# A change to a kernel

A Trainium2 kernel in raw Bass. Each change is traced through the code before it is run; then its result is given, and at the end why.

## The inputs

From the reference program:

~~~python
kernel_name = 'mk_xattn_ffn_d1_seqx_r2_c2380f'
_drawn_inputs = setup_inputs
def setup_inputs(seed: int=0):
    np.random.seed(seed)
    _w = jnp.asarray
    def _rec_inputs():
        import jax
        import jax.numpy as jnp
        _rk = jax.random.key(seed)
        x = -0.0003929 + 0.9999 * jax.random.normal(jax.random.fold_in(_rk, 1), (8, 512, 2048), jnp.float32)
        _lenS = 512 - jax.random.randint(jax.random.fold_in(_rk, 7), (8,), 0, max(1, 512 // 4) + 1, jnp.int32)
        _lenS2 = 512 - jax.random.randint(jax.random.fold_in(_rk, 8), (8,), 0, max(1, 512 // 4) + 1, jnp.int32)
        _ctx_4096P = jax.random.normal(jax.random.fold_in(_rk, 11), (8, 16, 2048), jnp.float32)
        _ctx_4096c = jax.random.dirichlet(jax.random.fold_in(_rk, 511), 0.3 * jnp.ones((16,), jnp.float32), (8, 512))
        _ctx_4096t = jnp.einsum('bsk,bkd->bsd', _ctx_4096c, _ctx_4096P)
        _ctx_4096t = _ctx_4096t * jax.lax.rsqrt(jnp.mean(jnp.square(_ctx_4096t)) + 1e-12) * 0.953939
        ctx_4096 = 2.81802e-05 + 1.00001 * (_ctx_4096t + 0.3 * jax.random.normal(jax.random.fold_in(_rk, 611), (8, 512, 2048), jnp.float32))
        return (x, ctx_4096)
    x, ctx_4096 = _rec_inputs()
    def _L0_xattn_setup():
        import jax, jax.numpy as jnp
        import numpy as np
        EMB_DIM = 256
        HEADS = 8
        key = jax.random.key(seed)
        kq, kk, kv = jax.random.split(key, 3)
        B, C, N = (8, EMB_DIM, 2048)
        q = jax.random.normal(kq, (B, C, N), dtype=jnp.float32)
        k = jax.random.normal(kk, (B, C, N), dtype=jnp.float32)
        v = jax.random.normal(kv, (B, C, N), dtype=jnp.float32)
        return {'q': q, 'k': k, 'v': v}
    _L0_xattn_all = _L0_xattn_setup()
    _L0_xattn_in = {k: v for k, v in _L0_xattn_all.items() if k in ()}
    del _L0_xattn_all
    def _L0_ffn_setup():
        import jax, jax.numpy as jnp
        import numpy as np
        LORA_SCALE = 16.0 / jnp.sqrt(16.0)
        TOP_K = 2
        key = jax.random.key(seed)
        k1, k2, k3, k4 = jax.random.split(key, 4)
        B_, S, D, O, E, R = (4, 1024, 2048, 2048, 4, 16)
        x = jax.random.normal(k1, (B_, S, D), dtype=jnp.float32)
        router_w = jax.random.normal(k2, (E, D), dtype=jnp.float32) * 0.02
        A = jax.random.normal(k3, (E, R, D), dtype=jnp.float32) * 0.02
        B = jax.random.normal(k4, (O,), dtype=jnp.float32)
        B = jax.random.normal(k4, (E, O, R), dtype=jnp.float32) * 0.02
        return {'x': x, 'router_w': router_w, 'A': A, 'B': B}
    _L0_ffn_all = _L0_ffn_setup()
    _L0_ffn_in = {k: v for k, v in _L0_ffn_all.items() if k in ('router_w', 'A', 'B')}
    del _L0_ffn_all
    return {'x': x, 'ctx_4096': ctx_4096, 'L0_ffn_router_w': _L0_ffn_in['router_w'], 'L0_ffn_A': _L0_ffn_in['A'], 'L0_ffn_B': _L0_ffn_in['B']}
def setup_inputs(seed=0):
    import zlib
    import numpy as np
    out = dict(_drawn_inputs(seed))
    spreads = {}
    factors = {}
    for name, (base, spread) in spreads.items():
        noise = np.random.default_rng([zlib.crc32(name.encode()), seed]).standard_normal(out[name].shape)
        drawn = base * np.exp(spread * noise) if base else spread * noise
        out[name] = jnp.asarray(drawn.astype(out[name].dtype))
    for name, factor in factors.items():
        out[name] = (out[name] * factor).astype(out[name].dtype)
    return out
~~~

## The kernel

This version passes the check below.

~~~python
from contextlib import ExitStack
import concourse.bass as bass
from concourse import mybir
P = 128
ALU = mybir.AluOpType
ACT = mybir.ActivationFunctionType
AX = mybir.AxisListType
F32 = mybir.dt.float32
F32R = mybir.dt.float32r
BF16 = mybir.dt.bfloat16
EPS = 1e-5
LORA_SCALE = 4.0
RING = 4
G = 4
CH = 4
DH = 64
class Tile:
    def __init__(self, turn, c):
        self.turn, self.c = turn, c
    def __add__(self, n):
        return Tile(self.turn, self.c + n)
    def __sub__(self, n):
        return Tile(self.turn, self.c - n)
    def count(self, per_tile, more=0):
        return self.turn * (4 * per_tile) + (self.c * per_tile + more)
    def uses(self, by=1):
        return self.turn * by + (self.c // RING) * by
    @property
    def slot(self):
        return self.c % RING
    @property
    def par(self):
        return self.c % 2
    def live(self, tiles):
        return not isinstance(self.turn, int) or 0 <= 4 * self.turn + self.c < tiles
def after(eng, sem, value):
    if not isinstance(value, int) or value > 0:
        eng.wait_ge(sem, value)
def run_slots(nc, eng, first, last, loop_first, loop_last, body):
    turns = (loop_last - loop_first + 1) // 4
    for s in range(first, loop_first):
        body(Tile(0, s))
    with eng.Fori(0, turns) as turn:
        for j in range(4):
            body(Tile(turn, loop_first + j))
    for s in range(loop_first + 4 * turns, last + 1):
        body(Tile(0, s))
def xattn_lora_moe_kernel(nc, x, ctx_in, router_w, A, B, out):
    NB, C, N = x.shape
    E, R, _ = A.shape
    ER = E * R
    NT = NB * C // P
    NCH = N // P
    W = N // G
    NQ = 96
    assert NCH == G * CH and ER == 64 and ER + E <= NQ and W == 512 and P == 2 * DH
    x_rows = x.rearrange("b c n -> (b c) n")
    ctx_rows = ctx_in.rearrange("b c n -> (b c) n")
    out_rows = out.rearrange("b c n -> (b c) n")
    with ExitStack() as stack:
        def sb(name, shape, dt=F32):
            return stack.enter_context(nc.sbuf_tensor(name, shape, dt))
        def bank(name, shape=(P, 512)):
            return stack.enter_context(nc.psum_tensor(name, list(shape), F32))
        def sem(name):
            return stack.enter_context(nc.semaphore(name))
        ctx_sb = sb("ctx_sb", [P, RING, N])
        x_sb = sb("x_sb", [P, RING, N])
        x1_sb = sb("x1_sb", [P, RING, N])
        q_sb = sb("q_sb", [P, 2, N])
        vT = sb("vT", [P, 2, CH, P + 2])
        ekT = sb("ekT", [P, 2, CH, P])
        attnT = sb("attnT", [P, 2, CH, P])
        x1T = sb("x1T", [P, 2, CH, P])
        kv_bd = sb("kv_bd", [P, 2, 2 * (DH + 1)])
        rden = sb("rden", [P, 2, CH])
        junk = sb("junk", [P, 2, W], BF16)
        kmax_parts = sb("kmax_parts", [P, RING, G])
        kmax = sb("kmax", [P, RING])
        bn_parts = sb("bn_parts", [P, RING, G, 6])
        bn_out = sb("bn_out", [P, RING, 2])
        var1e = sb("var1e", [P, RING])
        rstd1 = sb("rstd1", [P, RING])
        nbias1 = sb("nbias1", [P, RING])
        rz = sb("rz", [P, RING])
        x1_sums = sb("x1_sums", [P, RING, G])
        x1_sum = sb("x1_sum", [P, RING])
        negmean2 = sb("negmean2", [P, RING])
        x1_sq = sb("x1_sq", [P, RING, G])
        var2 = sb("var2", [P, RING])
        var2e = sb("var2e", [P, RING])
        rstd2 = sb("rstd2", [P, RING])
        cen = sb("cen", [P, NQ])
        lmax = sb("lmax", [P, 1])
        lbias = sb("lbias", [P, 1])
        beats = sb("beats", [P, E, 2 * E])
        beats_m = sb("beats_m", [P, E, 2 * E])
        rank = sb("rank", [P, E])
        gexp = sb("gexp", [P, E])
        gsel = sb("gsel", [P, E])
        gsum = sb("gsum", [P, 1])
        grec = sb("grec", [P, 1])
        cen_scaled = sb("cen_scaled", [P, ER])
        mid = sb("mid", [P, ER])
        mid_hl = sb("mid_hl", [P, 2, ER], F32R)
        midT = sb("midT", [P, P], F32R)
        ident = sb("ident", [P, P])
        minus_half = sb("minus_half", [P, 1])
        ones = sb("ones", [P, P])
        order_mask = sb("order_mask", [P, E, 2 * E])
        w_rows = sb("w_rows", [NQ, N])
        wT = sb("wT", [P, NCH, NQ])
        w_sums = sb("w_sums", [P, NQ])
        b_rows = sb("b_rows", [P, E, NCH, R])
        b_twice = sb("b_twice", [P, NCH, 2, E, R])
        b_hi = sb("b_hi", [P, N], F32R)
        b_lo = sb("b_lo", [P, N], F32R)
        ctxT_ps = bank("ctxT_ps")
        attn_ps = bank("attn_ps")
        x1T_ps = bank("x1T_ps")
        delta_ps = bank("delta_ps")
        kv_ps = bank("kv_ps")
        raw_ps = bank("raw_ps")
        num_ps = bank("num_ps", (P, 2, 512))
        spare = [x1T_ps, delta_ps, raw_ps]
        ctx_landed = [sem(f"ctx_landed{i}") for i in range(RING)]
        x_landed = [sem(f"x_landed{i}") for i in range(RING)]
        out_stored = [sem(f"out_stored{i}") for i in range(RING)]
        w_landed = sem("w_landed")
        r_landed = sem("r_landed")
        b_landed = [sem(f"b_landed{e}") for e in range(E)]
        ident_zeroed = sem("ident_zeroed")
        ident_made = sem("ident_made")
        pool_consts = sem("pool_consts")
        w_pad = sem("w_pad")
        wT_turned = sem("wT_turned")
        wT_copied = sem("wT_copied")
        w_summed = sem("w_summed")
        w_sums_copied = sem("w_sums_copied")
        b_twice_made = sem("b_twice_made")
        b_turned = sem("b_turned")
        b_hi_made = sem("b_hi_made")
        b_lo_made = sem("b_lo_made")
        ctxT_done = sem("ctxT_done")
        kv_done = sem("kv_done")
        num_done = sem("num_done")
        attn_done = sem("attn_done")
        x1T_done = sem("x1T_done")
        raw_done = sem("raw_done")
        midT_done = sem("midT_done")
        delta_done = sem("delta_done")
        kvT_made = sem("kvT_made")
        q_made = sem("q_made")
        x1T_copied = sem("x1T_copied")
        squares_made = sem("squares_made")
        gexp_made = sem("gexp_made")
        midT_copied = sem("midT_copied")
        kmax_parts_made = sem("kmax_parts_made")
        kmax_made = sem("kmax_made")
        bn_parts_made = sem("bn_parts_made")
        bn_made = sem("bn_made")
        var1e_made = sem("var1e_made")
        rstd1_made = sem("rstd1_made")
        nbias1_made = sem("nbias1_made")
        rz_made = sem("rz_made")
        kv_copied = sem("kv_copied")
        rden_made = sem("rden_made")
        attnT_made = sem("attnT_made")
        x1_made = sem("x1_made")
        x1_sum_made = sem("x1_sum_made")
        negmean2_made = sem("negmean2_made")
        var2_made = sem("var2_made")
        var2e_made = sem("var2e_made")
        rstd2_made = sem("rstd2_made")
        cen_made = sem("cen_made")
        lmax_made = sem("lmax_made")
        lbias_made = sem("lbias_made")
        beats_made = sem("beats_made")
        beats_masked = sem("beats_masked")
        rank_made = sem("rank_made")
        gsel_made = sem("gsel_made")
        grec_made = sem("grec_made")
        cen_scaled_made = sem("cen_scaled_made")
        mid_made = sem("mid_made")
        mid_hi_made = sem("mid_hi_made")
        mid_lo_made = sem("mid_lo_made")
        out_made = sem("out_made")
        ctx_shifted = sem("ctx_shifted")
        def cols(g):
            return slice(g * W, (g + 1) * W)
        POOL_CONSTS = 8 + 2 * (E - 1)
        block = stack.enter_context(nc.Block())
        @block.sync
        def _(sp):
            def load_ctx(t):
                sp.dma_start(ctx_sb[:, t.slot, :], ctx_rows[bass.ts(t.count(1), P), :]).then_inc(ctx_landed[t.slot], 16)
            def load_x(t):
                sp.dma_start(x_sb[:, t.slot, :], x_rows[bass.ts(t.count(1), P), :]).then_inc(x_landed[t.slot], 16)
            load_ctx(Tile(0, 0))
            load_ctx(Tile(0, 1))
            load_x(Tile(0, 0))
            sp.dma_start(w_rows[0:ER, :], A.rearrange("e r n -> (e r) n")).then_inc(w_landed, 16)
            sp.wait_ge(w_pad, 1)
            sp.dma_start(w_rows[ER:ER + E, :], router_w).then_inc(r_landed, 16)
            load_ctx(Tile(0, 2))
            load_x(Tile(0, 1))
            for e in range(E):
                sp.dma_start(b_rows[:, e, :, :], B[e].rearrange("(p j) r -> p j r", j=NCH)).then_inc(b_landed[e], 16)
            load_ctx(Tile(0, 3))
            load_x(Tile(0, 2))
            load_x(Tile(0, 3))
            def slot(s):
                if (s - 4).live(NT):
                    t = s - 4
                    after(sp, out_made, t.count(G, G))
                    sp.dma_start(out_rows[bass.ts(t.count(1), P), :], x1_sb[:, t.slot, :]).then_inc(out_stored[t.slot], 16)
                if (s + 4).live(NT):
                    if s.live(NT):
                        after(sp, ctxT_done, s.count(G, G))
                    load_ctx(s + 4)
                if (s + 3).live(NT) and (s - 1).live(NT):
                    after(sp, x1_made, (s - 1).count(G, G))
                    load_x(s + 3)
            run_slots(nc, sp, 0, NT + 3, 4, NT - 5, slot)
            for i in range(RING):
                sp.wait_ge(out_stored[i], 16 * (NT // RING))
        @block.gpsimd
        def _(pool):
            pool.memset(ident[:], 0.0).then_inc(ident_zeroed, 1)
            pool.wait_ge(ident_zeroed, 1)
            pool.affine_select(out=ident[:], in_=ident[:], compare_op=ALU.not_equal, fill=1.0, base=0,
                               pattern=[[-1, P]], channel_multiplier=1).then_inc(ident_made, 1)
            pool.wait_ge(ident_made, 1)
            order = order_mask
            fills = [(ones[:], 1.0), (vT[:, 0, :, P:P + 2], 1.0), (vT[:, 1, :, P:P + 2], 1.0), (kv_bd[:], 0.0),
                     (minus_half[:], -0.5), (order[:], 0.0)]
            fills += [(kv_bd[h * DH:(h + 1) * DH, :, h * (DH + 1) + DH:h * (DH + 1) + DH + 1], 1.0) for h in range(2)]
            fills += [(order[:, e, e + 1:E], 1.0) for e in range(E - 1)]
            fills += [(order[:, e, E:E + e], 1.0) for e in range(1, E)]
            assert len(fills) == POOL_CONSTS
            for n, (what, value) in enumerate(fills):
                if n >= 1:
                    pool.wait_ge(pool_consts, n)
                pool.memset(what, value).then_inc(pool_consts, 1)
            def root(t, var, rstd, ready, made):
                if t.live(NT):
                    after(pool, ready, t.count(1, 1))
                    pool.tensor_tensor(rstd[:, t.slot:t.slot + 1], var[:, t.slot:t.slot + 1], minus_half[:],
                                       ALU.pow).then_inc(made, 1)
            def slot(s):
                root(s - 3, var2e, rstd2, var2e_made, rstd2_made)
                t = s + 1
                if t.live(NT) and not (isinstance(t.turn, int) and t.c == 0):
                    after(pool, kmax_made, t.count(1, 1))
                    pool.tensor_tensor(ctx_sb[:, t.slot, :], ctx_sb[:, t.slot, :],
                                       kmax[:, t.slot:t.slot + 1].to_broadcast([P, N]),
                                       ALU.subtract).then_inc(ctx_shifted, 1)
                root(s + 1, var1e, rstd1, var1e_made, rstd1_made)
            run_slots(nc, pool, -1, NT + 2, 4, NT - 2, slot)
        @block.tensor
        def _(pe):
            pe.wait_ge(ident_made, 1)
            def turn_w():
                pe.wait_ge(w_landed, 16)
                pe.wait_ge(r_landed, 16)
                for g in range(G):
                    if g >= 3:
                        pe.wait_ge(wT_copied, g - 2)
                    for j in range(CH):
                        c = g * CH + j
                        mm = pe.transpose(spare[g % 3][:, j * NQ:(j + 1) * NQ], w_rows[:, c * P:(c + 1) * P],
                                          ident[0:NQ, 0:NQ])
                    mm.then_inc(wT_turned, 1)
            def sum_w():
                pe.wait_ge(pool_consts, POOL_CONSTS)
                pe.wait_ge(wT_copied, G)
                for c in range(NCH):
                    mm = pe.matmul(raw_ps[:, 0:NQ], ones[:], wT[:, c, :], start=(c == 0), stop=(c == NCH - 1))
                mm.then_inc(w_summed, 1)
            def turn_b(g):
                if g == 0:
                    pe.wait_ge(b_twice_made, 2)
                    pe.wait_ge(wT_copied, G)
                if g >= 2:
                    pe.wait_ge(b_lo_made, g - 1)
                for j in range(CH):
                    mm = pe.transpose(spare[g % 2][:, j * P:(j + 1) * P],
                                      b_twice[:, g * CH + j, :, :, :].rearrange("p d e r -> p (d e r)"), ident[:])
                mm.then_inc(b_turned, 1)
            def turn_ctx(t, g):
                if not t.live(NT):
                    return
                if g == 0:
                    after(pe, ctx_shifted, t.count(1, 1))
                after(pe, kvT_made, t.count(2 * G, 2 * g))
                for j in range(CH):
                    c = g * CH + j
                    mm = pe.transpose(ctxT_ps[:, j * P:(j + 1) * P], ctx_sb[:, t.slot, c * P:(c + 1) * P], ident[:])
                mm.then_inc(ctxT_done, 1)
            def kv(t, g):
                if not t.live(NT):
                    return
                if g == 0:
                    after(pe, kv_copied, t.count(2))
                after(pe, kvT_made, t.count(2 * G, 2 * g + 2))
                for j in range(CH):
                    mm = pe.matmul(kv_ps[:, 0:P + 2], ekT[:, g % 2, j, :], vT[:, g % 2, j, :],
                                   start=(g == 0 and j == 0), stop=(g == G - 1 and j == CH - 1))
                mm.then_inc(kv_done, 1)
            def numerator(t, g):
                if not t.live(NT):
                    return
                if g == 0:
                    after(pe, kv_copied, t.count(2, 2))
                after(pe, q_made, t.count(G, g + 1))
                after(pe, attnT_made, t.count(G, g))
                for j in range(CH):
                    c = g * CH + j
                    at = (j % 2) * 2 * (DH + 1)
                    mm = pe.matmul(num_ps[:, j // 2, at:at + 2 * (DH + 1)], q_sb[:, t.par, c * P:(c + 1) * P],
                                   kv_bd[:, t.par, :], start=True, stop=True)
                mm.then_inc(num_done, 1)
            def turn_attn(t, g):
                if not t.live(NT):
                    return
                after(pe, attnT_made, t.count(G, g + 1))
                after(pe, x1_made, t.count(G, g))
                for j in range(CH):
                    mm = pe.transpose(attn_ps[:, j * P:(j + 1) * P], attnT[:, g % 2, j, :], ident[:])
                mm.then_inc(attn_done, 1)
            def turn_x1(t, g):
                if not t.live(NT):
                    return
                after(pe, x1_made, t.count(G, g + 1))
                after(pe, x1T_copied, t.count(G, g))
                for j in range(CH):
                    c = g * CH + j
                    mm = pe.transpose(x1T_ps[:, j * P:(j + 1) * P], x1_sb[:, t.slot, c * P:(c + 1) * P], ident[:])
                mm.then_inc(x1T_done, 1)
            def project(t, g):
                if not t.live(NT):
                    return
                if g == 0:
                    after(pe, cen_made, t.count(1))
                after(pe, x1T_copied, t.count(G, g + 1))
                for j in range(CH):
                    mm = pe.matmul(raw_ps[:, 0:NQ], x1T[:, g % 2, j, :], wT[:, g * CH + j, :],
                                   start=(g == 0 and j == 0), stop=(g == G - 1 and j == CH - 1))
                mm.then_inc(raw_done, 1)
            def turn_mid(t):
                if not t.live(NT):
                    return
                after(pe, mid_lo_made, t.count(1, 1))
                after(pe, out_made, t.count(G))
                pe.transpose(delta_ps[:, 0:P], mid_hl[:].rearrange("p d m -> p (d m)").bitcast(F32),
                             ident[:]).then_inc(midT_done, 1)
            def delta(t, g):
                if not t.live(NT):
                    return
                after(pe, midT_copied, t.count(1, 1))
                after(pe, out_made, t.count(G, g))
                pe.matmul(delta_ps[:], midT[:], b_hi[:, cols(g)], start=True, stop=False)
                pe.matmul(delta_ps[:], midT[:], b_lo[:, cols(g)], start=False, stop=True).then_inc(delta_done, 1)
            def slot(s):
                early = isinstance(s.turn, int)
                if early and s.c == 1:
                    turn_b(0)
                    turn_b(1)
                if early and s.c == 2:
                    pe.wait_ge(w_sums_copied, 1)
                    pe.wait_ge(b_lo_made, G)
                for g in range(G):
                    turn_ctx(s, g)
                    if g >= 1:
                        kv(s, g - 1)
                    turn_x1(s - 2, g)
                    if g >= 1:
                        project(s - 2, g - 1)
                        turn_attn(s - 1, g - 1)
                    if g == 2:
                        turn_mid(s - 3)
                    numerator(s - 1, g)
                    if g == 0:
                        delta(s - 4, G - 1)
                    if g >= 2:
                        delta(s - 3, g - 2)
                kv(s, G - 1)
                project(s - 2, G - 1)
                turn_attn(s - 1, G - 1)
                delta(s - 3, G - 2)
                if early and s.c == 0:
                    turn_w()
                if early and s.c == 1:
                    turn_b(2)
                    turn_b(3)
                    sum_w()
            run_slots(nc, pe, 0, NT + 3, 4, NT - 1, slot)
        @block.scalar
        def _(act):
            def copy_wT():
                for g in range(G):
                    act.wait_ge(wT_turned, g + 1)
                    act.activation(wT[:, g * CH:(g + 1) * CH, :],
                                   spare[g % 3][:, 0:CH * NQ].rearrange("p (j w) -> p j w", j=CH),
                                   ACT.Copy).then_inc(wT_copied, 1)
            def copy_w_sums():
                act.wait_ge(w_summed, 1)
                act.activation(w_sums[:], raw_ps[:, 0:NQ], ACT.Copy).then_inc(w_sums_copied, 1)
            def b_high(g):
                act.wait_ge(b_turned, g + 1)
                act.activation(b_hi[:].rearrange("k (p j) -> k j p", j=NCH)[:, g * CH:(g + 1) * CH, :],
                               spare[g % 2][:].rearrange("k (j p) -> k j p", j=CH), ACT.Copy).then_inc(b_hi_made, 1)
            def transposed_ctx(t, g):
                if not t.live(NT):
                    return
                after(act, ctxT_done, t.count(G, g + 1))
                after(act, kv_done, t.count(G, g - 1))
                act.activation(vT[:, g % 2, :, 0:P], ctxT_ps[:].rearrange("p (j c) -> p j c", j=CH),
                               ACT.Copy).then_inc(kvT_made, 1)
                act.activation(ekT[:, g % 2, :, :], ctxT_ps[:].rearrange("p (j c) -> p j c", j=CH),
                               ACT.Exp).then_inc(kvT_made, 1)
            def query(t, g):
                if not t.live(NT):
                    return
                if g == 0:
                    after(act, nbias1_made, t.count(1, 1))
                after(act, num_done, (t - 2).count(G, g + 1))
                act.activation(q_sb[:, t.par, cols(g)], x_sb[:, t.slot, cols(g)], ACT.Exp,
                               bias=nbias1[:, t.slot:t.slot + 1],
                               scale=rstd1[:, t.slot:t.slot + 1]).then_inc(q_made, 1)
            def copy_x1T(t, g):
                if not t.live(NT):
                    return
                after(act, x1T_done, t.count(G, g + 1))
                after(act, raw_done, t.count(G, g - 1))
                act.activation(x1T[:, g % 2, :, :], x1T_ps[:].rearrange("p (j c) -> p j c", j=CH),
                               ACT.Copy).then_inc(x1T_copied, 1)
            def square(t, g):
                if not t.live(NT):
                    return
                if g == 0:
                    after(act, negmean2_made, t.count(1, 1))
                after(act, squares_made, t.count(G, g - 1))
                act.activation(junk[:, g % 2, :], x1_sb[:, t.slot, cols(g)], ACT.Square,
                               bias=negmean2[:, t.slot:t.slot + 1],
                               accum_out=x1_sq[:, t.slot, g:g + 1]).then_inc(squares_made, 1)
            def copy_kv(t):
                if not t.live(NT):
                    return
                after(act, rz_made, t.count(1, 1))
                after(act, num_done, (t - 1).count(G))
                for h in range(2):
                    rows = slice(h * DH, (h + 1) * DH)
                    act.activation(kv_bd[rows, t.par, h * (DH + 1):h * (DH + 1) + DH], kv_ps[rows, h * DH:(h + 1) * DH],
                                   ACT.Copy, scale=rz[rows, t.slot:t.slot + 1]).then_inc(kv_copied, 1)
            def gate_exp(t):
                if not t.live(NT):
                    return
                after(act, lbias_made, t.count(1, 1))
                act.activation(gexp[:], cen[:, ER:ER + E], ACT.Exp, bias=lbias[:, 0:1],
                               scale=rstd2[:, t.slot:t.slot + 1]).then_inc(gexp_made, 1)
            def copy_midT(t):
                if not t.live(NT):
                    return
                after(act, midT_done, t.count(1, 1))
                after(act, delta_done, t.count(G))
                act.activation(midT[:], delta_ps[:, 0:P], ACT.Copy).then_inc(midT_copied, 1)
            def slot(s):
                early = isinstance(s.turn, int)
                if early and s.c == 1:
                    b_high(0)
                    b_high(1)
                for g in range(G):
                    transposed_ctx(s, g)
                    copy_x1T(s - 2, g)
                    if g == 2:
                        copy_midT(s - 3)
                    query(s, g)
                    if g == 0:
                        gate_exp(s - 3)
                    square(s - 2, g)
                copy_kv(s)
                if early and s.c == 0:
                    copy_wT()
                if early and s.c == 1:
                    b_high(2)
                    b_high(3)
                    copy_w_sums()
            act.wait_ge(pool_consts, POOL_CONSTS)
            run_slots(nc, act, 0, NT + 2, 4, NT - 1, slot)
        @block.vector
        def _(dve):
            def b_twice_parts():
                for e in range(E):
                    dve.wait_ge(b_landed[e], 16)
                for d in range(2):
                    dve.tensor_copy(b_twice[:, :, d, :, :], b_rows[:].rearrange("p e j r -> p j e r")).then_inc(b_twice_made, 1)
            def b_low(groups):
                for g in groups:
                    dve.wait_ge(b_hi_made, g + 1)
                    both = spare[g % 2]
                    hi = b_hi[:].rearrange("k (p j) -> k j p", j=NCH)[:, g * CH:(g + 1) * CH, :]
                    lo = b_lo[:].rearrange("k (p j) -> k j p", j=NCH)[:, g * CH:(g + 1) * CH, :]
                    dve.tensor_tensor(lo, both[:].rearrange("k (j p) -> k j p", j=CH), hi,
                                      ALU.subtract).then_inc(b_lo_made, 1)
            def max_part(t, g):
                if not t.live(NT):
                    return
                if g == 0:
                    after(dve, ctx_landed[t.slot], t.uses(16) + 16)
                dve.tensor_reduce(kmax_parts[:, t.slot, g:g + 1], ctx_sb[:, t.slot, cols(g)], AX.X,
                                  ALU.max).then_inc(kmax_parts_made, 1)
            def max_whole(t):
                if not t.live(NT):
                    return
                after(dve, kmax_parts_made, t.count(G, G))
                dve.tensor_reduce(kmax[:, t.slot:t.slot + 1], kmax_parts[:, t.slot, :], AX.X,
                                  ALU.max).then_inc(kmax_made, 1)
            def bn_part(t, g):
                if not t.live(NT):
                    return
                if g == 0:
                    after(dve, x_landed[t.slot], t.uses(16) + 16)
                dve.bn_stats(bn_parts[:, t.slot, g, :], x_sb[:, t.slot, cols(g)]).then_inc(bn_parts_made, 1)
            def ln1(t, step):
                if not t.live(NT):
                    return
                i = t.slot
                if step == 0:
                    dve.bn_aggr(bn_out[:, i, :], bn_parts[:, i, :, :].rearrange("p g s -> p (g s)")).then_inc(bn_made, 1)
                if step == 1:
                    after(dve, bn_made, t.count(1, 1))
                    dve.tensor_scalar(var1e[:, i:i + 1], bn_out[:, i, 1:2], EPS, None, ALU.add).then_inc(var1e_made, 1)
                if step == 2:
                    after(dve, rstd1_made, t.count(1, 1))
                    dve.tensor_scalar(nbias1[:, i:i + 1], bn_out[:, i, 0:1], rstd1[:, i:i + 1], -1.0, ALU.mult,
                                      ALU.mult).then_inc(nbias1_made, 1)
            def kv_recip(t):
                if (t + 1).live(NT):
                    after(dve, bn_parts_made, (t + 1).count(G, G))
                if not t.live(NT):
                    return
                after(dve, kv_done, t.count(G, G))
                dve.reciprocal(rz[:, t.slot:t.slot + 1], kv_ps[:, P:P + 1]).then_inc(rz_made, 1)
            heads = num_ps[:, :, 0:4 * (DH + 1)].rearrange("p b (k w) -> p b k w", w=DH + 1)
            def den_recip(t, g):
                if not t.live(NT):
                    return
                after(dve, num_done, t.count(G, g + 1))
                dve.reciprocal(rden[:], heads[:, :, :, DH]).then_inc(rden_made, 1)
            def normalise(t, g):
                if not t.live(NT):
                    return
                after(dve, rden_made, t.count(G, g + 1))
                after(dve, attn_done, t.count(G, g - 1))
                dve.tensor_tensor(attnT[:, g % 2, :, :].rearrange("p (b j) (h d) -> p b (j h) d", b=2, h=2),
                                  heads[:, :, :, 0:DH], rden[:].unsqueeze(3).to_broadcast([P, 2, CH, DH]),
                                  ALU.mult).then_inc(attnT_made, 1)
            def add_x(t, g):
                if not t.live(NT):
                    return
                if g == 0:
                    after(dve, out_stored[t.slot], t.uses(16))
                after(dve, attn_done, t.count(G, g + 1))
                dve.scalar_tensor_tensor(out=x1_sb[:, t.slot, cols(g)], in0=attn_ps[:], scalar=kmax[:, t.slot:t.slot + 1],
                                         in1=x_sb[:, t.slot, cols(g)], op0=ALU.add, op1=ALU.add,
                                         accum_out=x1_sums[:, t.slot, g:g + 1]).then_inc(x1_made, 1)
            def mean2(t, step):
                if not t.live(NT):
                    return
                i = t.slot
                if step == 0:
                    after(dve, x1_made, t.count(G, G))
                    dve.tensor_reduce(x1_sum[:, i:i + 1], x1_sums[:, i, :], AX.X, ALU.add).then_inc(x1_sum_made, 1)
                if step == 1:
                    after(dve, x1_sum_made, t.count(1, 1))
                    dve.tensor_scalar(negmean2[:, i:i + 1], x1_sum[:, i:i + 1], -1.0 / N, None,
                                      ALU.mult).then_inc(negmean2_made, 1)
            def gate(t, step):
                if not t.live(NT):
                    return
                i = t.slot
                lg = cen[:, ER:ER + E]
                them = lg.unsqueeze(1).to_broadcast([P, E, E])
                it = lg.unsqueeze(2).to_broadcast([P, E, E])
                if step == "variance sum":
                    after(dve, squares_made, t.count(G, G))
                    dve.tensor_reduce(var2[:, i:i + 1], x1_sq[:, i, :], AX.X, ALU.add).then_inc(var2_made, 1)
                if step == "centre":
                    after(dve, raw_done, t.count(G, G))
                    dve.scalar_tensor_tensor(out=cen[:], in0=w_sums[:], scalar=negmean2[:, i:i + 1],
                                             in1=raw_ps[:, 0:NQ], op0=ALU.mult, op1=ALU.add).then_inc(cen_made, 1)
                if step == "variance":
                    after(dve, var2_made, t.count(1, 1))
                    dve.tensor_scalar(var2e[:, i:i + 1], var2[:, i:i + 1], 1.0 / N, EPS, ALU.mult,
                                      ALU.add).then_inc(var2e_made, 1)
                if step == "logit maximum":
                    after(dve, cen_made, t.count(1, 1))
                    dve.tensor_reduce(lmax[:], lg, AX.X, ALU.max).then_inc(lmax_made, 1)
                if step == "greater":
                    dve.tensor_tensor(beats[:, :, 0:E], them, it, ALU.is_gt).then_inc(beats_made, 1)
                if step == "logit bias":
                    after(dve, rstd2_made, t.count(1, 1))
                    after(dve, lmax_made, t.count(1, 1))
                    dve.tensor_scalar(lbias[:], lmax[:], rstd2[:, i:i + 1], -1.0, ALU.mult,
                                      ALU.mult).then_inc(lbias_made, 1)
                if step == "greater or equal":
                    dve.tensor_tensor(beats[:, :, E:2 * E], them, it, ALU.is_ge).then_inc(beats_made, 1)
                if step == "mask":
                    after(dve, beats_made, t.count(2, 2))
                    dve.tensor_tensor(beats_m[:], beats[:], order_mask[:], ALU.mult).then_inc(beats_masked, 1)
                if step == "rank":
                    after(dve, beats_masked, t.count(1, 1))
                    dve.tensor_reduce(rank[:], beats_m[:], AX.X, ALU.add).then_inc(rank_made, 1)
                if step == "select":
                    after(dve, rank_made, t.count(1, 1))
                    after(dve, gexp_made, t.count(1, 1))
                    dve.scalar_tensor_tensor(out=gsel[:], in0=rank[:], scalar=2.0, in1=gexp[:], op0=ALU.is_lt,
                                             op1=ALU.mult, accum_out=gsum[:]).then_inc(gsel_made, 1)
                if step == "over sum":
                    after(dve, gsel_made, t.count(1, 1))
                    dve.reciprocal(grec[:], gsum[:]).then_inc(grec_made, 1)
                if step == "scaled middle":
                    dve.tensor_scalar(cen_scaled[:], cen[:, 0:ER], rstd2[:, i:i + 1], LORA_SCALE, ALU.mult,
                                      ALU.mult).then_inc(cen_scaled_made, 1)
                if step == "middle":
                    after(dve, cen_scaled_made, t.count(1, 1))
                    after(dve, grec_made, t.count(1, 1))
                    dve.scalar_tensor_tensor(out=mid[:].rearrange("p (e r) -> p e r", e=E),
                                             in0=cen_scaled[:].rearrange("p (e r) -> p e r", e=E),
                                             scalar=grec[:, 0:1], in1=gsel[:].unsqueeze(2).to_broadcast([P, E, R]),
                                             op0=ALU.mult, op1=ALU.mult).then_inc(mid_made, 1)
                if step == "high part":
                    after(dve, mid_made, t.count(1, 1))
                    after(dve, midT_done, t.count(1))
                    dve.tensor_copy(mid_hl[:, 0, :], mid[:]).then_inc(mid_hi_made, 1)
                if step == "low part":
                    after(dve, mid_hi_made, t.count(1, 1))
                    dve.tensor_tensor(mid_hl[:, 1, :], mid[:], mid_hl[:, 0, :], ALU.subtract).then_inc(mid_lo_made, 1)
            def add_delta(t, g):
                if not t.live(NT):
                    return
                after(dve, delta_done, t.count(G, g + 1))
                dve.tensor_tensor(x1_sb[:, t.slot, cols(g)], delta_ps[:], x1_sb[:, t.slot, cols(g)],
                                  ALU.add).then_inc(out_made, 1)
            def slot(s):
                early = isinstance(s.turn, int)
                if early and s.c == 1:
                    b_low((0, 1))
                gate(s - 3, "variance sum")
                gate(s - 3, "centre")
                ln1(s, 2)
                gate(s - 3, "variance")
                gate(s - 3, "logit maximum")
                gate(s - 3, "greater")
                den_recip(s - 1, 0)
                max_part(s + 2, 0)
                normalise(s - 1, 0)
                gate(s - 3, "logit bias")
                gate(s - 3, "greater or equal")
                gate(s - 3, "scaled middle")
                add_delta(s - 4, G - 1)
                gate(s - 3, "mask")
                bn_part(s + 1, 0)
                gate(s - 3, "rank")
                add_x(s - 1, 0)
                gate(s - 3, "select")
                den_recip(s - 1, 1)
                gate(s - 3, "over sum")
                normalise(s - 1, 1)
                gate(s - 3, "middle")
                gate(s - 3, "high part")
                max_part(s + 2, 1)
                gate(s - 3, "low part")
                add_x(s - 1, 1)
                bn_part(s + 1, 1)
                den_recip(s - 1, 2)
                max_part(s + 2, 2)
                normalise(s - 1, 2)
                add_delta(s - 3, 0)
                max_part(s + 2, 3)
                bn_part(s + 1, 2)
                add_x(s - 1, 2)
                den_recip(s - 1, 3)
                max_whole(s + 2)
                bn_part(s + 1, 3)
                normalise(s - 1, 3)
                add_delta(s - 3, 1)
                kv_recip(s)
                ln1(s + 1, 0)
                add_x(s - 1, 3)
                ln1(s + 1, 1)
                mean2(s - 1, 0)
                add_delta(s - 3, 2)
                mean2(s - 1, 1)
                if early and s.c == -2:
                    dve.wait_ge(kmax_made, 1)
                    dve.tensor_scalar(ctx_sb[:, 0, :], ctx_sb[:, 0, :], kmax[:, 0:1], None,
                                      ALU.subtract).then_inc(ctx_shifted, 1)
                if early and s.c == 0:
                    b_twice_parts()
                if early and s.c == 1:
                    b_low((2, 3))
                    dve.wait_ge(pool_consts, POOL_CONSTS)
                    dve.wait_ge(w_sums_copied, 1)
            dve.memset(w_rows[ER:NQ, :], 0.0).then_inc(w_pad, 1)
            run_slots(nc, dve, -2, NT + 3, 5, NT - 3, slot)
_INS = ["x", "ctx_4096", "L0_ffn_router_w", "L0_ffn_A", "L0_ffn_B"]
_OUTS = [((8, 512, 2048), "float32")]
def kernel(**inputs):
    import numpy as _np
    import concourse.bacc as _bacc
    from concourse import mybir as _mybir
    from concourse.bass_utils import run_bass_kernel_spmd as _run
    nc = _bacc.Bacc("TRN2", target_bir_lowering=False, num_devices=1)
    arrays, args = {}, []
    for name in _INS:
        a = _np.ascontiguousarray(inputs[name])
        arrays[f"in_{name}_dram"] = a
        args.append(nc.dram_tensor(f"in_{name}_dram", a.shape, _mybir.dt.from_np(a.dtype), kind="ExternalInput").ap())
    for i, (shape, dtype) in enumerate(_OUTS):
        dt = _mybir.dt.from_np(_np.dtype(dtype))
        args.append(nc.dram_tensor(f"out_{i}_dram", shape, dt, kind="ExternalOutput").ap())
    xattn_lora_moe_kernel(nc, *args)
    r = _run(nc, [arrays], core_ids=[0])
    return r.results[0]["out_0_dram"]
~~~

## The check

Each version is built for the chip and then run in the instruction-level simulator with its race detector on. The run must end, and the outputs must be finite and agree with the reference within bounds. A version can fail by a data race, a semaphore race, a deadlock, NaN or inf, wrong values, a read of memory that it has not written, or a refusal by the build. The simulator fills memory that was never written with NaN and refuses most reads of bytes that still belong to an earlier tile.

## Change 1, to the kernel above

~~~diff
--- before.py
+++ after.py
@@ -45,6 +45,9 @@
             body(Tile(turn, loop_first + j))
     for s in range(loop_first + 4 * turns, last + 1):
         body(Tile(0, s))
+def repeat(eng, times, body):
+    with eng.Fori(0, times):
+        body()
 def xattn_lora_moe_kernel(nc, x, ctx_in, router_w, A, B, out):
     NB, C, N = x.shape
     E, R, _ = A.shape
@@ -122,8 +125,10 @@
         kv_ps = bank("kv_ps")
         raw_ps = bank("raw_ps")
         num_ps = bank("num_ps", (P, 2, 512))
+        last_delta = [delta_ps, attn_ps, ctxT_ps, kv_ps]
         spare = [x1T_ps, delta_ps, raw_ps]
         ctx_landed = [sem(f"ctx_landed{i}") for i in range(RING)]
+        ctx0_landed = [sem(f"ctx0_landed{g}") for g in range(G - 1)]
         x_landed = [sem(f"x_landed{i}") for i in range(RING)]
         out_stored = [sem(f"out_stored{i}") for i in range(RING)]
         w_landed = sem("w_landed")
@@ -185,9 +190,15 @@
         mid_hi_made = sem("mid_hi_made")
         mid_lo_made = sem("mid_lo_made")
         out_made = sem("out_made")
+        ctx0_shifted = sem("ctx0_shifted")
         ctx_shifted = sem("ctx_shifted")
         def cols(g):
             return slice(g * W, (g + 1) * W)
+        def ending(t):
+            return isinstance(t.turn, int) and t.c >= NT - 2
+        def delta_bank(t, g):
+            return last_delta[g] if ending(t) else delta_ps
+        WARM_UP = 10
         POOL_CONSTS = 8 + 2 * (E - 1)
         block = stack.enter_context(nc.Block())
         @block.sync
@@ -196,7 +207,9 @@
                 sp.dma_start(ctx_sb[:, t.slot, :], ctx_rows[bass.ts(t.count(1), P), :]).then_inc(ctx_landed[t.slot], 16)
             def load_x(t):
                 sp.dma_start(x_sb[:, t.slot, :], x_rows[bass.ts(t.count(1), P), :]).then_inc(x_landed[t.slot], 16)
-            load_ctx(Tile(0, 0))
+            for g in range(G):
+                landed = ctx0_landed[g] if g < G - 1 else ctx_landed[0]
+                sp.dma_start(ctx_sb[:, 0, cols(g)], ctx_rows[0:P, cols(g)]).then_inc(landed, 16)
             load_ctx(Tile(0, 1))
             load_x(Tile(0, 0))
             sp.dma_start(w_rows[0:ER, :], A.rearrange("e r n -> (e r) n")).then_inc(w_landed, 16)
@@ -212,6 +225,12 @@
             def slot(s):
                 if (s - 4).live(NT):
                     t = s - 4
+                    if isinstance(t.turn, int) and t.c == NT - 1:
+                        for g in range(G):
+                            sp.wait_ge(out_made, t.count(G, g + 1))
+                            sp.dma_start(out_rows[t.c * P:(t.c + 1) * P, cols(g)],
+                                         x1_sb[:, t.slot, cols(g)]).then_inc(out_stored[t.slot], 16)
+                        return
                     after(sp, out_made, t.count(G, G))
                     sp.dma_start(out_rows[bass.ts(t.count(1), P), :], x1_sb[:, t.slot, :]).then_inc(out_stored[t.slot], 16)
                 if (s + 4).live(NT):
@@ -223,7 +242,7 @@
                     load_x(s + 3)
             run_slots(nc, sp, 0, NT + 3, 4, NT - 5, slot)
             for i in range(RING):
-                sp.wait_ge(out_stored[i], 16 * (NT // RING))
+                sp.wait_ge(out_stored[i], 16 * (NT // RING + (G - 1 if i == Tile(0, NT - 1).slot else 0)))
         @block.gpsimd
         def _(pool):
             pool.memset(ident[:], 0.0).then_inc(ident_zeroed, 1)
@@ -260,6 +279,10 @@
         @block.tensor
         def _(pe):
             pe.wait_ge(ident_made, 1)
+            def turn_identity():
+                for _ in range(4):
+                    pe.transpose(raw_ps[:, 0:P], ident[:], ident[:])
+            repeat(pe, WARM_UP, turn_identity)
             def turn_w():
                 pe.wait_ge(w_landed, 16)
                 pe.wait_ge(r_landed, 16)
@@ -290,7 +313,9 @@
             def turn_ctx(t, g):
                 if not t.live(NT):
                     return
-                if g == 0:
+                if isinstance(t.turn, int) and t.c == 0 and g < G - 1:
+                    pe.wait_ge(ctx0_shifted, g + 1)
+                elif g == 0 or isinstance(t.turn, int) and t.c == 0:
                     after(pe, ctx_shifted, t.count(1, 1))
                 after(pe, kvT_made, t.count(2 * G, 2 * g))
                 for j in range(CH):
@@ -351,16 +376,20 @@
                 if not t.live(NT):
                     return
                 after(pe, mid_lo_made, t.count(1, 1))
-                after(pe, out_made, t.count(G))
+                after(pe, out_made, (t - 1).count(G, 1) if ending(t - 1) else t.count(G))
                 pe.transpose(delta_ps[:, 0:P], mid_hl[:].rearrange("p d m -> p (d m)").bitcast(F32),
                              ident[:]).then_inc(midT_done, 1)
             def delta(t, g):
                 if not t.live(NT):
                     return
                 after(pe, midT_copied, t.count(1, 1))
-                after(pe, out_made, t.count(G, g))
-                pe.matmul(delta_ps[:], midT[:], b_hi[:, cols(g)], start=True, stop=False)
-                pe.matmul(delta_ps[:], midT[:], b_lo[:, cols(g)], start=False, stop=True).then_inc(delta_done, 1)
+                ps = delta_bank(t, g)
+                if not ending(t):
+                    after(pe, out_made, t.count(G, g))
+                elif ending(t - 1):
+                    pe.wait_ge(out_made, (t - 1).count(G, g + 1))
+                pe.matmul(ps[:], midT[:], b_hi[:, cols(g)], start=True, stop=False)
+                pe.matmul(ps[:], midT[:], b_lo[:, cols(g)], start=False, stop=True).then_inc(delta_done, 1)
             def slot(s):
                 early = isinstance(s.turn, int)
                 if early and s.c == 1:
@@ -380,14 +409,18 @@
                     if g == 2:
                         turn_mid(s - 3)
                     numerator(s - 1, g)
-                    if g == 0:
+                    if g == 0 and not ending(s - 4):
                         delta(s - 4, G - 1)
-                    if g >= 2:
+                    if g >= 2 and not ending(s - 3):
                         delta(s - 3, g - 2)
                 kv(s, G - 1)
                 project(s - 2, G - 1)
                 turn_attn(s - 1, G - 1)
-                delta(s - 3, G - 2)
+                if ending(s - 3):
+                    for g in range(G):
+                        delta(s - 3, g)
+                else:
+                    delta(s - 3, G - 2)
                 if early and s.c == 0:
                     turn_w()
                 if early and s.c == 1:
@@ -475,13 +508,16 @@
                     copy_x1T(s - 2, g)
                     if g == 2:
                         copy_midT(s - 3)
-                    query(s, g)
+                    if not (early and s.c == 0):
+                        query(s, g)
                     if g == 0:
                         gate_exp(s - 3)
                     square(s - 2, g)
                 copy_kv(s)
                 if early and s.c == 0:
                     copy_wT()
+                    for g in range(G):
+                        query(s, g)
                 if early and s.c == 1:
                     b_high(2)
                     b_high(3)
@@ -506,7 +542,9 @@
             def max_part(t, g):
                 if not t.live(NT):
                     return
-                if g == 0:
+                if isinstance(t.turn, int) and t.c == 0:
+                    dve.wait_ge(ctx0_landed[g] if g < G - 1 else ctx_landed[0], 16)
+                elif g == 0:
                     after(dve, ctx_landed[t.slot], t.uses(16) + 16)
                 dve.tensor_reduce(kmax_parts[:, t.slot, g:g + 1], ctx_sb[:, t.slot, cols(g)], AX.X,
                                   ALU.max).then_inc(kmax_parts_made, 1)
@@ -641,10 +679,13 @@
                 if not t.live(NT):
                     return
                 after(dve, delta_done, t.count(G, g + 1))
-                dve.tensor_tensor(x1_sb[:, t.slot, cols(g)], delta_ps[:], x1_sb[:, t.slot, cols(g)],
+                dve.tensor_tensor(x1_sb[:, t.slot, cols(g)], delta_bank(t, g)[:], x1_sb[:, t.slot, cols(g)],
                                   ALU.add).then_inc(out_made, 1)
             def slot(s):
                 early = isinstance(s.turn, int)
+                if early and s.c == NT + 2:
+                    last_gates(s - 3)
+                    return
                 if early and s.c == 1:
                     b_low((0, 1))
                 gate(s - 3, "variance sum")
@@ -659,7 +700,8 @@
                 gate(s - 3, "logit bias")
                 gate(s - 3, "greater or equal")
                 gate(s - 3, "scaled middle")
-                add_delta(s - 4, G - 1)
+                if not ending(s - 4):
+                    add_delta(s - 4, G - 1)
                 gate(s - 3, "mask")
                 bn_part(s + 1, 0)
                 gate(s - 3, "rank")
@@ -677,7 +719,8 @@
                 den_recip(s - 1, 2)
                 max_part(s + 2, 2)
                 normalise(s - 1, 2)
-                add_delta(s - 3, 0)
+                if not ending(s - 3):
+                    add_delta(s - 3, 0)
                 max_part(s + 2, 3)
                 bn_part(s + 1, 2)
                 add_x(s - 1, 2)
@@ -685,24 +728,49 @@
                 max_whole(s + 2)
                 bn_part(s + 1, 3)
                 normalise(s - 1, 3)
-                add_delta(s - 3, 1)
+                if not ending(s - 3):
+                    add_delta(s - 3, 1)
                 kv_recip(s)
                 ln1(s + 1, 0)
                 add_x(s - 1, 3)
                 ln1(s + 1, 1)
                 mean2(s - 1, 0)
-                add_delta(s - 3, 2)
+                if not ending(s - 3):
+                    add_delta(s - 3, 2)
                 mean2(s - 1, 1)
                 if early and s.c == -2:
                     dve.wait_ge(kmax_made, 1)
-                    dve.tensor_scalar(ctx_sb[:, 0, :], ctx_sb[:, 0, :], kmax[:, 0:1], None,
-                                      ALU.subtract).then_inc(ctx_shifted, 1)
+                    for g in range(G):
+                        dve.tensor_scalar(ctx_sb[:, 0, cols(g)], ctx_sb[:, 0, cols(g)], kmax[:, 0:1], None,
+                                          ALU.subtract).then_inc(ctx0_shifted if g < G - 1 else ctx_shifted, 1)
                 if early and s.c == 0:
                     b_twice_parts()
                 if early and s.c == 1:
                     b_low((2, 3))
                     dve.wait_ge(pool_consts, POOL_CONSTS)
                     dve.wait_ge(w_sums_copied, 1)
+            def last_gates(t):
+                gate(t, "centre")
+                gate(t, "variance sum")
+                gate(t, "logit maximum")
+                gate(t, "greater")
+                gate(t, "variance")
+                gate(t, "greater or equal")
+                add_delta(t - 1, 0)
+                gate(t, "mask")
+                gate(t, "logit bias")
+                gate(t, "rank")
+                gate(t, "scaled middle")
+                add_delta(t - 1, 1)
+                gate(t, "select")
+                gate(t, "over sum")
+                gate(t, "middle")
+                gate(t, "high part")
+                gate(t, "low part")
+                for g in (2, 3):
+                    add_delta(t - 1, g)
+                for g in range(G):
+                    add_delta(t, g)
             dve.memset(w_rows[ER:NQ, :], 0.0).then_inc(w_pad, 1)
             run_slots(nc, dve, -2, NT + 3, 5, NT - 3, slot)
 _INS = ["x", "ctx_4096", "L0_ffn_router_w", "L0_ffn_A", "L0_ffn_B"]
~~~

### Trace

1. The diff, in its order.
 - `repeat`: a `Fori` helper.
 - `last_delta`: four existing PSUM tensors as delta banks. `ctx0_landed[0..2]` and `ctx0_shifted`: four new semaphores. `ending` and `delta_bank`: chosen for tiles 30 and 31 (NT = 32).
 - SP: the ctx load of tile 0 becomes four column DMAs; the store of tile 31 becomes four; the final wait on `out_stored[3]` grows.
 - PE: 10×4 identity transposes into `raw_ps[:, 0:128]`; `turn_ctx` waits for tile 0; `turn_mid` and `delta` waits; the deltas of tiles 30 and 31 move to the slot end.
 - ACT: the queries of tile 0 move after `copy_wT`.
 - DVE: `max_part` waits, the tile 0 shift in four pieces, `add_delta` bank, ending tiles skipped, slot 34 replaced by `last_gates(31)`.

2. Loop spans. PE: `4, NT - 1` gives 7 turns, slots 4..31, tail 32..35. DVE: `5, NT - 3` gives 25 // 4 = 6 turns, slots 5..28, tail 29..35. SP: 4..27 looped, tail 28..35. ACT: 4..31 looped, tail 32..34. `ending` is false inside a loop because `turn` is not an int. Does any loop handle the delta of tile 30 or 31? PE slot 31 reaches s-3 = 28, and DVE slot 28 reaches 25, so both ending tiles are in tails. `ending(32)` is also true in PE slot 35, but `delta(32, g)` returns at `live`.

3. Tile 0 load. `max_part(0, g)` waits 16 on `ctx0_landed[g]`, and `ctx_landed[0]` for g = 3. Each semaphore has one DMA, so 16 is the full count. `ctx_landed[0]` is still at 16 after tile 0, so tile 4's wait `t.uses(16) + 16` = 32 stays right. `load_ctx(4)` waits `ctxT_done` 4, after the PE transposes, which follow the shifts, which follow the maxima and DMAs.

4. Tile 0 shift. DVE waits `kmax_made` 1, then writes columns 0..2 with `ctx0_shifted` 1, 2, 3 and column 3 with `ctx_shifted` 1. PE `turn_ctx(0, g)` waits g+1 for g < 3 and `ctx_shifted` ≥ 1 for g = 3; group g reads exactly `cols(g)`. Can Pool's increment for tile 1 satisfy that last wait early? Pool first waits `kmax_made` 2, issued by DVE in slot -1 after the fourth shift; the Trainium skill describes VectorE as a strict FIFO queue with a drain between operations, and the increment is attached to each instruction. The piece that increments `ctx_shifted` is the last one, so the order between DVE's and Pool's increments is kept.

5. Warm-up. PE waits `ident_made` 1, then writes `raw_ps[:, 0:128]` forty times. No other engine touches `raw_ps` before `turn_w` g = 2 writes it and increments `wT_turned`; ACT waits that count. The overwrites are PE against PE, and the Trainium skill says matmuls complete in program order, with PSUM writes landing in issue order. fp32 identity in, fp32 PSUM out is the form used by `turn_ctx`. The later sums in `raw_ps` begin with `start=True`. Closed.

6. ACT slot 0 now runs four ctx groups, `copy_kv(0)`, `copy_wT`, then `query(0, 0..3)`. Is there a cycle? `copy_kv(0)` needs `rz_made` 1; DVE slot 0 reaches `kv_recip(0)` needing only `kv_done` 4 and `bn_parts_made` 8, neither from a query. `copy_wT` needs `turn_w`, at the end of PE slot 0, where `numerator(-1)` is dead. The first user of q is `numerator(0, 0)` in PE slot 1, waiting on `q_made`. DVE's `b_low((0, 1))` in slot 1 waits for ACT's slot 1, reached once `nbias1_made` 1 (DVE slot 0) has come. `q_made` still counts tile 0 before tile 1. No cycle. `load_x(4)` waits `x1_made` 4, behind `q_made`, so `x_sb` slot 0 is safe.

7. PE slot 33: `delta(29, 3)` at g = 0, `turn_x1(31, g)`, `turn_mid(30)` at g = 2, `project(31, 3)`, then `delta(30, 0..3)`. `turn_mid(30)`: `ending(29)` is false, so it waits `out_made` 120, reached by `add_delta(29, 3)` in DVE slot 33, before that slot's high part. `delta(30, g)` has no `out_made` wait. Is each bank free?
 - `delta_ps`: `midT_copied` 31 follows ACT's read.
 - `attn_ps`: last read by `add_x(31, 3)`; `turn_x1(31, 3)` has waited `x1_made` 128.
 - `ctxT_ps`: last read by the Exp of tile 31, g = 3; `kv(31, 3)` has waited `kvT_made` 256.
 - `kv_ps`: read by `kv_recip(31)` and `copy_kv(31)`; `numerator(31, 0)` waited `kv_copied` 64, and ACT waited `rz_made` 32 before copying.
 All are free with ordered waits.

8. PE slot 34: `turn_mid(31)` waits `mid_lo_made` 32 and `out_made` 30*4+1 = 121, so `add_delta(30, 0)` has released `delta_ps`. ACT's `copy_midT(31)` waits `delta_done` 124, so all matmuls of tile 30 have read `midT`. `delta(31, g)` waits 121 + g, exactly the read of the same bank by `add_delta(30, g)`. The bank conflict question closes there: PE enters bank g only after DVE has left it.

9. DVE slot 34: `last_gates(31)`. "centre" now precedes "variance sum", whose `squares_made` wait used to prove `negmean2` ready. Is `negmean2` still ordered? "centre" waits `raw_done` 128; `project(31, 3)` waited `x1T_copied` 128; ACT issued `copy_x1T(31, 3)` after `square(31, 0)` had waited `negmean2_made` 32. The chain holds.
 Overwritten scratch: `cen` was last read by ACT in `gate_exp(30)`, covered by the `gexp_made` wait in "select" of tile 30, and by DVE reads whose counts "mask", "logit bias" and "middle" waited. `mid` was last read by the low part of tile 30; `add_delta(30, 0)` waits `delta_done` 121, which follows `mid_lo_made` 31, before "middle". "mask" waits `beats_made` 64, and both comparisons precede it. "scaled middle" follows the `rstd2_made` wait in "logit bias".

10. Deadlock in the last slots? `add_delta(30, 0)` and `(30, 1)` wait 121 and 122, issued in PE slot 33 without needing tile 31's gates. "variance" feeds Pool slot 34's root, "logit bias" feeds `gate_exp(31)`, and `gexp_made` 32 feeds "select". After "low part", PE transposes and ACT copies; PE's `delta(31, 2)` waits 123, given by `add_delta(30, 2)`, which needs only `delta_done` 123. The final adds follow. `raw_done` 128 is issued before the tile 30 deltas. No cycle. The early return in slot 34 drops only calls on dead tiles and `add_delta(30, 3)`, which `last_gates` issues. Slot 35 has nothing live.

11. Stores. SP slot 34 waits 124 for tile 30. Slot 35 waits 125..128 and stores one column group each; the `return` skips only dead loads. Slot 3 gets 7 full stores and 4 quarter stores, 11*16 = 176; the wait is 16*(8+3) = 176. The intermediate `add_x(31, 0)` wait is 112, before any quarter store can be issued, so mixed completions cannot mislead it.

12. Resources and operands: four semaphores on roughly eighty, under the 256 on the core, of which some are reserved; no SBUF or PSUM tensor is added. Each delta output is one 512-column fp32 bank with the same `F32R` operands, and DVE reads one PSUM input. `last_gates` is defined before `run_slots` calls it.

13. No fault was found. The riskiest access is `delta(30, 1..3)` into `attn_ps`, `ctxT_ps` and `kv_ps` without an `out_made` wait; it is closed by `after(pe, x1_made, t.count(G, g + 1))`, the `kvT_made` wait and the `kv_copied` wait, all met earlier on PE. The remaining doubt is the race detector's treatment of the repeated unsignalled warm-up transposes. The forecast is a pass.

Verdict before the run: it passes the check (chance of passing: 91 in 100).

### Result

The version passed the check.

## Why change 1 passed

A near version failed with a data race:

~~~text
PsumBankConflict: PSUM bank conflict (core 0): PE WRITE(ctxT_ps) and the earlier DVE READ(ctxT_ps) both use PSUM bank 0, partitions 0-31, and nothing orders them: the earlier instruction is DVE instruction #1478 and engine PE is only synchronized with DVE instructions through #1477.
Prior Instruction I-3521 : DVE TensorTensor wait:S[delta_done]>=123 out=[dt.float32@x1_sb_set+5120:[[8192, 128], [1, 512]]] in=[dt.float32@ctxT_ps_set:[[512, 128], [1, 512]], dt.float32@x1_sb_set+5120:[[8192, 128], [1, 512]]] op=AluOpType.add  update:S[out_made]++1
[cut]
~~~

From that version to this one:

~~~diff
--- before.py
+++ after.py
@@ -46,4 +46,7 @@
     for s in range(loop_first + 4 * turns, last + 1):
         body(Tile(0, s))
+def repeat(eng, times, body):
+    with eng.Fori(0, times):
+        body()
 def xattn_lora_moe_kernel(nc, x, ctx_in, router_w, A, B, out):
     NB, C, N = x.shape
@@ -277,7 +280,8 @@
         def _(pe):
             pe.wait_ge(ident_made, 1)
-            with pe.Fori(0, WARM_UP):
+            def turn_identity():
                 for _ in range(4):
                     pe.transpose(raw_ps[:, 0:P], ident[:], ident[:])
+            repeat(pe, WARM_UP, turn_identity)
             def turn_w():
                 pe.wait_ge(w_landed, 16)
@@ -373,5 +377,5 @@
                     return
                 after(pe, mid_lo_made, t.count(1, 1))
-                after(pe, out_made, t.count(G) if not ending(t) else (t - 1).count(G, 1) )
+                after(pe, out_made, (t - 1).count(G, 1) if ending(t - 1) else t.count(G))
                 pe.transpose(delta_ps[:, 0:P], mid_hl[:].rearrange("p d m -> p (d m)").bitcast(F32),
                              ident[:]).then_inc(midT_done, 1)
@@ -383,4 +387,6 @@
                 if not ending(t):
                     after(pe, out_made, t.count(G, g))
+                elif ending(t - 1):
+                    pe.wait_ge(out_made, (t - 1).count(G, g + 1))
                 pe.matmul(ps[:], midT[:], b_hi[:, cols(g)], start=True, stop=False)
                 pe.matmul(ps[:], midT[:], b_lo[:, cols(g)], start=False, stop=True).then_inc(delta_done, 1)
~~~

The easiest place to break is the bank reuse between the last two tiles. Tile 30's `add_delta(30, 2)` reads `ctxT_ps` and tile 31's `delta(31, 2)` overwrites it. The new line `pe.wait_ge(out_made, (t - 1).count(G, g + 1))` makes PE wait for 30*4+3 = 123, the increment of that read.

The near version lacks the `elif ending(t - 1):` branch. Its message names DVE's TensorTensor with `delta_done` >= 123 reading `ctxT_ps`, which is `add_delta(30, 2)`. The PE writer is not named but is likely `delta(31, 2)`. PE was synchronized only through #1477, one short of #1478. In `last_gates` the instruction just before `add_delta(t - 1, 2)` is "low part", whose `mid_lo_made` reaches PE through `turn_mid(31)`. That wait covers g = 0 and 1, but not 2 and 3.

The rule comes from the message: a PE write and a DVE read of one PSUM bank and partitions need an order. The Trainium skill's PSUM page agrees for bank and quadrant.

The changed `turn_mid` wait is not the fault. For tile 31 both forms give 121, and for tile 30 `mid_lo_made` 31 already follows `add_delta(29, 3)` on DVE. The `repeat` helper emits the same loop.

On a chip. No chip run of this version is shown, and a pass in the simulator leaves that open.

The trace in hindsight. The forecast was right. Step 8 decided it: the waits 121 + g match `add_delta(30, g)` bank by bank.

Step 10 is false in "drops only calls on dead tiles and `add_delta(30, 3)`": the return also skips the 15 live `gate(31, ...)` calls, all 15 of which `last_gates` reissues, while `add_delta(30, 3)` was already skipped by `if not ending(s - 4)`. "Slot 35 has nothing live" is also false: s - 4 is tile 31, live, and the same guard skips it.

Step 13 ranks `delta(30, 1..3)` as riskiest. The near run shows the delicate reuse was by tile 31, which step 8 had closed. The pass settles the doubt about the warm-up transposes for the race detector only.

To carry over. When the last tiles spread one accumulator over several PSUM banks, check that the next tile's write to each bank waits for the previous tile's read of that same bank. A wait on an earlier reader-engine instruction covers only the reads issued before it.
